# Second layer's edge loop: rescheduling of save, place and mix across the scalar, tensor and pool engines

A Trainium2 kernel in raw Bass, reviewed for correctness before it was run.

## The reference

~~~python
import numpy as np
import jax
import jax.numpy as jnp
def _softmax(x, axis=-1):
    return jax.nn.softmax(x, axis=axis)
def _gelu(x):
    return jax.nn.gelu(x, approximate=True)
def _silu(x):
    return jax.nn.silu(x)
def _sigmoid(x):
    return jax.nn.sigmoid(x)
def _layernorm(x, axis=-1, eps=1e-05):
    m = jnp.mean(x, axis=axis, keepdims=True)
    v = jnp.var(x, axis=axis, keepdims=True)
    return (x - m) / jnp.sqrt(v + eps)
def _scatter_add(tgt, idx, src, axis=0):
    return tgt.at[idx].add(src)
def _segment_sum(src, seg, n):
    return jax.ops.segment_sum(src, seg, n)
kernel_name = 'mk_gnn_preln_d2_gnn_r8_4fd009'
def setup_inputs(seed: int=0):
    np.random.seed(seed)
    _w = jnp.asarray
    def _rec_inputs():
        import jax
        import jax.numpy as jnp
        _gk = jax.random.key(seed)
        x = -0.0002117 + 1 * jax.random.normal(jax.random.fold_in(_gk, 1), (1250, 512), jnp.float32)
        _s = jax.random.randint(jax.random.fold_in(_gk, 2), (20000,), 0, 1250, jnp.int32)
        _d = jax.random.randint(jax.random.fold_in(_gk, 3), (20000,), 0, 1250, jnp.int32)
        _loop = jnp.arange(1250, dtype=jnp.int32)
        src = jnp.concatenate([_s, _d, _loop])
        dst = jnp.concatenate([_d, _s, _loop])
        _o = jnp.argsort(dst, stable=True)
        src = src[_o]
        dst = dst[_o]
        edge_attr_512 = -8.16379e-05 + 0.999858 * jax.random.normal(jax.random.fold_in(_gk, 12), (41250, 512), jnp.float32)
        return (x, src, dst, edge_attr_512)
    x, src, dst, edge_attr_512 = _rec_inputs()
    def _L0_gnn_setup():
        import jax, jax.numpy as jnp
        import numpy as np
        N_NODES = 6250
        N_EDGES = 50000
        IN_DIM = 512
        OUT_DIM = 512
        key = jax.random.key(seed)
        k1, k2, k3, k4 = jax.random.split(key, 4)
        x = jax.random.normal(k1, (N_NODES, IN_DIM), dtype=jnp.float32)
        edge_index = jax.random.randint(k2, (2, N_EDGES), 0, N_NODES, dtype=jnp.int64)
        W = jax.random.normal(k3, (OUT_DIM, IN_DIM), dtype=jnp.float32) / np.sqrt(IN_DIM)
        b = jax.random.normal(k4, (OUT_DIM,), dtype=jnp.float32) * 0.01
        return {'x': x, 'edge_index': edge_index, 'W': W, 'b': b}
    _L0_gnn_all = _L0_gnn_setup()
    _L0_gnn_in = {k: v for k, v in _L0_gnn_all.items() if k in ('W', 'b')}
    del _L0_gnn_all
    def _L1_gnn_setup():
        import jax, jax.numpy as jnp
        import numpy as np
        N_NODES = 2500
        N_EDGES = 25000
        N_SEG = 16
        EXTENT = 32
        N_PATHS = 64
        OP_SIZE = N_SEG * EXTENT
        key = jax.random.key(seed)
        k1, k2, k3, k4, k5, k6 = jax.random.split(key, 6)
        x_nodes = jax.random.normal(k1, (N_NODES, OP_SIZE), dtype=jnp.float32)
        x_edges = jax.random.normal(k2, (N_EDGES, OP_SIZE), dtype=jnp.float32)
        path_coeffs = jax.random.normal(k3, (N_PATHS,), dtype=jnp.float32)
        src = jax.random.randint(k4, (N_EDGES,), 0, N_NODES, dtype=jnp.int64)
        dst = jax.random.randint(k5, (N_EDGES,), 0, N_NODES, dtype=jnp.int64)
        path_indices = jax.random.randint(k6, (N_PATHS, 3), 0, N_SEG, dtype=jnp.int64)
        return {'x_nodes': x_nodes, 'x_edges': x_edges, 'path_coeffs': path_coeffs, 'src': src, 'dst': dst, 'path_indices': path_indices}
    _L1_gnn_all = _L1_gnn_setup()
    _L1_gnn_in = {k: v for k, v in _L1_gnn_all.items() if k in ('path_coeffs', 'path_indices')}
    del _L1_gnn_all
    return {'x': x, 'src': src, 'dst': dst, 'edge_attr_512': edge_attr_512, 'L0_gnn_W': _L0_gnn_in['W'], 'L0_gnn_b': _L0_gnn_in['b'], 'L1_gnn_path_coeffs': _L1_gnn_in['path_coeffs'], 'L1_gnn_path_indices': _L1_gnn_in['path_indices']}
def reference(x, src, dst, edge_attr_512, L0_gnn_W, L0_gnn_b, L1_gnn_path_coeffs, L1_gnn_path_indices):
    import jax
    import jax.numpy as jnp
    def _L0_gnn_ref(x, edge_index, W, b):
        import jax, jax.numpy as jnp
        import numpy as np
        N_NODES = 6250
        N_EDGES = 50000
        IN_DIM = 512
        OUT_DIM = 512
        n = x.shape[0]
        loops = jnp.arange(n, dtype=edge_index.dtype)
        row = jnp.concatenate([edge_index[0], loops])
        col = jnp.concatenate([edge_index[1], loops])
        deg = jax.ops.segment_sum(jnp.ones(row.shape[0], dtype=x.dtype), row, num_segments=n)
        dis = jax.lax.rsqrt(deg)
        norm = dis[row] * dis[col]
        h = x @ W.T + b
        out = jax.ops.segment_sum(norm[:, None] * h[row], col, num_segments=n)
        return jax.nn.relu(out)
    def _L1_gnn_ref(x_nodes, x_edges, path_coeffs, src, dst, path_indices):
        import jax, jax.numpy as jnp
        import numpy as np
        N_NODES = 2500
        N_EDGES = 25000
        N_SEG = 16
        EXTENT = 32
        N_PATHS = 64
        OP_SIZE = N_SEG * EXTENT
        n_nodes = x_nodes.shape[0]
        x1 = x_nodes[src].reshape(-1, N_SEG, EXTENT)
        x2 = x_edges.reshape(-1, N_SEG, EXTENT)
        i1, i2, i3 = (path_indices[:, 0], path_indices[:, 1], path_indices[:, 2])
        contrib = path_coeffs[None, :, None] * x1[:, i1, :] * x2[:, i2, :]
        edge_out = jnp.zeros((x2.shape[0], N_SEG, EXTENT), x_nodes.dtype).at[:, i3, :].add(contrib)
        out = jnp.zeros((n_nodes, OP_SIZE), x_nodes.dtype).at[dst].add(edge_out.reshape(-1, OP_SIZE))
        return out
    edge_index = jnp.stack([src, dst])
    h = jnp.maximum(_layernorm(x, axis=-1), 0.0)
    x = x + _L0_gnn_ref(h, edge_index, L0_gnn_W, L0_gnn_b)
    h = jnp.maximum(_layernorm(x, axis=-1), 0.0)
    x = x + _L1_gnn_ref(h, edge_attr_512, L1_gnn_path_coeffs, src, dst, L1_gnn_path_indices)
    return x
_drawn_inputs = setup_inputs
def setup_inputs(seed=0):
    import zlib
    import numpy as np
    out = dict(_drawn_inputs(seed))
    spreads = {}
    factors = {'L0_gnn_b': 7.841}
    for name, (base, spread) in spreads.items():
        noise = np.random.default_rng([zlib.crc32(name.encode()), seed]).standard_normal(out[name].shape)
        drawn = base * np.exp(spread * noise) if base else spread * noise
        out[name] = jnp.asarray(drawn.astype(out[name].dtype))
    for name, factor in factors.items():
        out[name] = (out[name] * factor).astype(out[name].dtype)
    return out
~~~

## The kernel before

This version passed the check below.

Parts that the change does not touch are left out, as marked.

~~~python
import concourse.bass as bass
from concourse import mybir
from contextlib import ExitStack
from itertools import count
def gnn_layers_kernel(nc, x, src, dst, edge_attr, W, bias, coeffs, paths, out):
    fp32, bf16, fp16 = mybir.dt.float32, mybir.dt.bfloat16, mybir.dt.float16
    i32, u32 = mybir.dt.int32, mybir.dt.uint32
    ALU, ACT, AX = mybir.AluOpType, mybir.ActivationFunctionType, mybir.AxisListType
    ds = bass.ds
    P = 128
    N, D = x.shape
    E = edge_attr.shape[0]
    NP = coeffs.shape[0]
    U = 32
    EPS = 1e-5
    C = -(-N // P)
    assert C % 2 == 0
    LAST = N - (C - 1) * P
    K = D // P
    T = 7
    S4 = 4
    M = P // S4
    TI = S4 * T
    TB = TI // 2
    FULL = E // (P * TI)
    ITEMS = FULL + 1
    SIDES = S4 * ITEMS
    SF = S4 * FULL
    TL = 4
    REST = E - FULL * P * TI
    TR, TAIL = divmod(REST - (S4 - 1) * P * TL, P)
    AT_LAST = FULL * TI
    AT_REST = AT_LAST + (S4 - 1) * TL
    COLS = AT_REST + TR + 1
    NORMAL, LAST_ITEM = [T] * S4, [TL] * (S4 - 1) + [TR + 1]
    assert TL // 2 <= TR < TL and TAIL > 0
    CUT = [[(0, 4), (0, 4), (0, 3), (0, 3)], [(4, 7), (4, 7), (3, 7), (3, 7)]]
    CUT_LAST = [[(0, TL // 2)] * S4, [(TL // 2, n) for n in LAST_ITEM]]
    WINDOWS = N // M + 2
    PLACES = N // P + 2
    TOP = N + 2 * M - P
    FAR, STARTS, SPREADS, TURNS = SIDES, SIDES + ITEMS, SIDES + 2 * ITEMS, SIDES + 3 * ITEMS
    KEPT = SIDES + 4 * ITEMS
    G = 4
    PG = NP // G
    LATE = 14
    SURE = NP - LATE
    assert SURE > (G - 1) * PG
    TURN = 2 * G
    ORDER, ORDER_END = [0, 1, 2, 3], [0, 1, 2, 3]
    RING = 2 * T
    ROWS_A = 5
    LATER = 4
    DEG_A = 6
    CW = C * P
    AW = CW + M
    KW = C * M
    AWAY = 4096
    EXACT = 256
    EARLY = 3
    PARTS = 3
    AHEAD = 4
    NOWHERE = 8192
    BANK = 512
    FIELDS = [1, 3, 2]
    WORDS = [NP, -(-NP // 3), PG // 2]
    CHUNK = 6
    STEADY = (G - 1) * PG
    assert STEADY % (2 * CHUNK) == 0
    PAUSES = [PG // 4, 3 * PG // 4]
# ... lines 71 to 77 left out
    LAST_EDGE = FULL * P * TI
# ... lines 79 to 83 left out
    h2_dram = nc.dram_tensor("h2_rows", (N, D), fp32).ap()
    def offsets(sizes):
        at = [0]
        for n in sizes:
            at.append(at[-1] + n)
        return at
    def tiles_before(cut):
        return offsets([b - a for a, b in cut])
    ctx = ExitStack()
    with ctx:
        def sb(name, shape, dt):
            return ctx.enter_context(nc.sbuf_tensor(name, shape, dt))
        def sem(name):
            return ctx.enter_context(nc.semaphore(name))
# ... lines 98 to 210 left out
        S = sb("S", [P, NP * U], fp32)
# ... lines 212 to 220 left out
        psum = ctx.enter_context(nc.psum_tensor("psum", [P, 8 * BANK], fp32))
        ps = [psum[:, i * BANK:(i + 1) * BANK] for i in range(8)]
        key_sums = [psum[:, s * BANK:s * BANK + KW] for s in range(2)]
        MIX = 4
# ... lines 225 to 258 left out
        def agg_bank(c):
            return c if c < AHEAD else 4 + c % 4
        def group(turn, s):
            return turn * TURN + TURN + s + 1
        def group_before(turn, s):
            return turn * TURN + s + 1
        def item_turns(eng, item, turns, body, bases=False):
# ... lines 266 to 269 left out
            with eng.Fori(0, (far >> 5) + 1) as window:
                turn = eng.snap(turns, min_val=0, max_val=ITEMS * WINDOWS - 1)
                body(window, turn, at)
                eng.reg_add(turns, turns, 1)
        def product_turns(eng, item, turns, body):
            many = eng.value_load(meta[0:1, ds(item + TURNS, 1)], min_val=1, max_val=WINDOWS * PLACES)
            with eng.Fori(0, many) as again:
# ... lines 277 to 279 left out
        def placed_turns(eng, item, turns, body):
            far = eng.value_load(meta[0:1, ds(item + FAR, 1)], min_val=0, max_val=N - 1)
            spread = eng.value_load(meta[0:1, ds(item + SPREADS, 1)], min_val=1, max_val=PLACES)
            with eng.Fori(0, (far >> 5) + 1) as window:
                with eng.Fori(0, spread) as n:
                    turn = eng.snap(turns, min_val=0, max_val=ITEMS * WINDOWS * PLACES - 1)
                    body(window, n, turn)
                    eng.reg_add(turns, turns, 1)
        def keep_rows(eng, rows, at, window):
            for s in range(S4):
                eng.reg_mov(rows[s], at[s] + window * M)
# ... lines 291 to 293 left out
        def all_placed(turns):
            return {"val": turns, "min_val": 1, "max_val": ITEMS * WINDOWS * PLACES}
        def counter(eng, name, start=0):
            r = eng.alloc_register(name)
            eng.reg_mov(r, start)
            return r
        unpacked = count(0)
        def unpack(eng, word, field, fields, base):
            r = eng.alloc_register(f"offset{next(unpacked)}")
            if field:
# ... lines 304 to 310 left out
        def _(sp):
# ... lines 312 to 322 left out
            def load(item, turn):
                for j in range(2):
                    at = tiles_before(CUT[j])
                    sp.wait_ge(multiplied, group_before(turn, j * G + G - 1))
                    if j:
                        wait_rows(sp, x1_in[0], turn, TB)
                    for s in range(S4):
                        if j == 0 and s == EARLY:
# ... lines 331 to 333 left out
                        sp.dma_start(to, edge_full[:, ds(item * S4 + s, 1), a * D:b * D].rearrange("p b n -> p (b n)")
                                     ).then_inc(x2_in[j], 16)
            def load_last(again, turn):
                for j in range(2):
                    at = tiles_before(CUT_LAST[j])
                    sp.wait_ge(multiplied, group_before(turn, j * G + G - 1))
                    if j:
                        wait_rows(sp, x1_last[0], again, tiles_before(CUT_LAST[0])[-1])
                    for s in range(S4):
                        a, b = CUT_LAST[j][s]
# ... lines 344 to 354 left out
        def _(pool):
# ... lines 356 to 371 left out
            nc.gpsimd.memset(zeros_b[:, :], 0.0)
            nc.gpsimd.memset(acc[:, :], 0.0).then_inc(zeros_set, 1)
            nc.gpsimd.memset(countsT[:, 0:C // 2, :], 0.0).then_inc(countsT_cleared, 1)
            pool.wait_ge(span_ready, 1)
            nc.gpsimd.partition_all_reduce(span_all, span, P, bass.bass_isa.ReduceOp.max).then_inc(span_reduced, 1)
            pool.wait_ge(zeros_set, 2)
            pool.dma_start(out[N:N + 2 * M, :], acc[0:2 * M, :]).then_inc(out_added, 16)
            pool.wait_ge(meta_ready, 1)
            pool.wait_ge(consts_ready, 4)
            turn_count = counter(pool, "pool_turn0")
            def key_turn(item, window, turn, sizes):
                at = offsets(sizes)
                n = at[-1]
# ... lines 385 to 388 left out
                pool.wait_ge(key_step, 1)
                nc.gpsimd.tensor_scalar(clamped[:, 0:n], in_window[:, 0:n], 0.0, float(M - 1), ALU.max, ALU.min).then_inc(key_step, 1)
                nc.gpsimd.tensor_tensor(keys_next[:, 0:n], in_window[:, 0:n], src_chunk[:, cols], ALU.add).then_inc(key_step, 1)
                pool.wait_ge(key_step, 3)
                nc.gpsimd.tensor_tensor(clamped[:, 0:n], clamped[:, 0:n], in_window[:, 0:n], ALU.subtract).then_inc(key_step, 1)
                pool.wait_ge(key_step, 4)
                nc.gpsimd.tensor_scalar(clamped[:, 0:n], clamped[:, 0:n], float(AWAY), None, ALU.mult).then_inc(key_step, 1)
                pool.wait_ge(key_step, 5)
                for s in range(S4):
                    pool.wait_ge(hots_ready, turn * TI + ((s + 1) * T if n == TI else TI))
                    pool.sem_inc(pool_steps, 1)
                    side = slice(at[s], at[s + 1])
                    nc.gpsimd.tensor_tensor(keys[:, side], keys_next[:, side], clamped[:, side], ALU.add).then_inc(keys_ready, 1)
                pool.wait_ge(keys_ready, turn * S4 + S4)
                pool.sem_inc(pool_steps, 1)
# ... lines 404 to 412 left out
            steps = [0]
            def step(ins):
                steps[0] += 1
                ins.then_inc(path_step, 1)
# ... lines 417 to 484 left out
            step(nc.gpsimd.tensor_scalar(laid_sum[0:1, 0:3, :], laid_sum[0:1, 0:3, :], float(U), None, ALU.mult))
            step(nc.gpsimd.tensor_scalar(codes[0:1, 0:NP], laid_sum[0:1, 1, :], float(D), None, ALU.mult))
            both(codes[0:1, 0:NP], codes[0:1, 0:NP], laid_sum[0:1, 0, :], ALU.add)
            step(nc.gpsimd.tensor_copy(packed[0:1, 0:NP], codes[0:1, 0:NP]))
            row = codes[0:1, 0:WORDS[1] * FIELDS[1]]
            step(nc.gpsimd.memset(row, 0.0))
            step(nc.gpsimd.tensor_copy(row[:, 0:NP], laid_sum[0:1, 2, :]))
            pack(WORDS[0], row, WORDS[1], FIELDS[1], D)
            row = codes[0:1, 0:PG]
            step(nc.gpsimd.tensor_scalar(row, laid_sum[0:1, 3, NP - PG:NP], float(U), None, ALU.mult))
            pack(WORDS[0] + WORDS[1], row, WORDS[2], FIELDS[2], NP * U)
            step(nc.gpsimd.tensor_copy(n_kept, kept[0:1, :]))
            pool.sem_inc(paths_ready, 1)
            for i in range(2):
                pool.wait_ge(h2_stored[i], 16 * (C // 2))
            pool.wait_ge(xs_stored, 16 * C)
            pool.wait_ge(out_added, 16)
            pool.wait_ge(agg_summed, C)
            pool.wait_ge(items_ready, 2)
            pool.sem_inc(acc_ready, 1)
            turn_count = counter(pool, "pool_turn")
            newer = counter(pool, "pool_newer", TOP)
            older = counter(pool, "pool_older", TOP)
            def add_rows(rows, turn):
                row = pool.snap(rows, min_val=0, max_val=TOP)
                pool.wait_ge(out_added, turn * 16 + 16)
                pool.wait_ge(acc_ready, turn + 1)
                pool.sem_inc(pool_steps, 1)
                pool.dma_start(out[ds(row, P), :], acc[:, :], accum_op=ALU.add).then_inc(out_added, 16)
            def gather(j, tiles, landed):
                for t in tiles:
                    now = src_now[:, j * TB + t:j * TB + t + 1].bitcast(u32)
                    pool.indirect_dma_start(x1[:, j * TB + t, :], None, h2_dram[:, :],
                                            bass.IndirectOffsetOnAxis(ap=now, axis=0)).then_inc(landed, 16)
            def gather_turn(item, n_place, start, turn, cuts, landed):
                col = item * TI
                for j in range(2):
                    n = tiles_before(cuts[j])[-1]
                    pool.wait_ge(multiplied, group_before(turn, j * G))
                    pool.sem_inc(pool_steps, 1)
                    nc.gpsimd.tensor_copy(src_now[:, j * TB:j * TB + n], src_cols[:, ds(col, n)]).then_inc(idx_copied, 1)
                    col = col + n
                    pool.wait_ge(idx_copied, turn * 2 + j + 1)
                    pool.wait_ge(multiplied, group_before(turn, j * G + G - 1))
                    pool.sem_inc(pool_steps, 1)
                    gather(j, range(0, n // 2), landed[j][0])
                    if j == 1:
                        add_rows(older, turn)
                    gather(j, range(n // 2, n), landed[j][1])
                pool.reg_mov(older, newer)
                pool.reg_mov(newer, start + n_place * P)
                pool.reg_alu(newer, newer, TOP, ALU.min)
            def gather_item(item, cuts, landed):
                start = pool.value_load(meta[0:1, ds(item + STARTS, 1)], min_val=0, max_val=TOP)
                placed_turns(pool, item, turn_count, lambda w, n, turn: gather_turn(item, n, start, turn, cuts, landed))
            with pool.Fori(0, ITEMS - 1) as item:
                gather_item(item, CUT, x1_in)
            gather_item(ITEMS - 1, CUT_LAST, x1_last)
            total = pool.snap(**all_placed(turn_count))
            add_rows(older, total)
            add_rows(newer, total + 1)
            pool.wait_ge(out_added, total * 16 + 48)
        @block.vector
        def _(dve):
            chain = [0]
            def link(ins):
                chain[0] += 1
                ins.then_inc(v_chain, 1)
                dve.wait_ge(v_chain, chain[0])
            def reduce_sides(to, columns, op):
                nc.vector.tensor_reduce(to[:, 0:SF], by_column(columns)[0], AX.X, op)
# ... lines 556 to 558 left out
            nc.vector.tensor_copy(iota_h, iota_i[:, 0:KW]).then_inc(consts_ready, 1)
            nc.vector.tensor_scalar(shift_w[:, :], iota_i[:, 0:WINDOWS], float(M), None, ALU.mult).then_inc(consts_ready, 1)
            nc.vector.tensor_copy(iota_f[:, :], iota_i[:, 0:M]).then_inc(consts_ready, 1)
            nc.vector.tensor_copy(iota_p[:, :], iota_i[:, 0:P]).then_inc(items_ready, 1)
# ... lines 563 to 575 left out
            nc.vector.scalar_tensor_tensor(src_row, src_chunk, float(-P // M), src_f, ALU.mult, ALU.add)
            nc.vector.scalar_tensor_tensor(minus_row, src_chunk, float(P // M), src_f, ALU.mult, ALU.subtract).then_inc(consts_ready, 1)
            by_item = [ap[:, 0:AT_LAST].rearrange("p (i c) -> p i c", c=TI) for ap in (src_cols, src_i)]
            last_item = [ap[:, AT_LAST:COLS].rearrange("p (i c) -> p i c", i=1) for ap in (src_cols, src_i)]
# ... lines 580 to 614 left out
            def add_counts(s, half, used):
# ... lines 616 to 619 left out
                nc.vector.tensor_tensor(to, key_sums[s % 2].rearrange("p (c n) -> p c n", n=M), to,
                                        ALU.add).then_inc(counts_added, 1)
            def key_hot_turn(item, window, turn, at, sizes):
                first = offsets(sizes)
                for s in range(S4):
                    dve.wait_ge(keys_ready, turn * S4 + (s + 1))
                    for t in range(sizes[s]):
# ... lines 627 to 631 left out
                        nc.vector.tensor_scalar(key_hot[:, n % RING, :], iota_h, keys[:, n:n + 1], None,
                                                ALU.is_equal).then_inc(hots_ready, 1 if n + 1 < first[-1] else TI - n)
                        if t == min(LATER, sizes[s] - 1):
                            add_counts((s - 1) % S4, turn * S4 + s, turn * TI + (TI + first[s]))
# ... lines 636 to 641 left out
            add_counts(S4 - 1, total * S4, total * TI + TI)
            dve.wait_ge(counts_added, total * S4 + 2)
            nc.vector.tensor_reduce(deg[:, DEG_A:C], countsT[:, DEG_A:C, :], AX.X, ALU.add).then_inc(g_ready, 1)
            dve.wait_ge(g_ready, 1)
# ... lines 646 to 729 left out
            def late_products(s, first, tiles, p):
                if p < NP:
                    with dve.If(kept_n > p):
                        late_products(s, first, tiles, p + 2)
                        for m in range(p, min(p + 2, NP)):
                            product(s, first, tiles, m)
            def product_slot(turn, s, block, first, tiles):
                dve.wait_ge(summed, group(turn, s - 2))
                dve.sem_inc(vector_steps, 1)
                if block == G - 1:
                    late_products(s, first, tiles, SURE)
                for p in range(block * PG, min((block + 1) * PG, SURE)):
                    last = product(s, first, tiles, p)
                    if p < STEADY and p % CHUNK == CHUNK // 2:
                        load_pairs(p // CHUNK + 1)
                    if p % PG in PAUSES:
                        cell = (2 * s + PAUSES.index(p % PG)) * (M // 2)
                        nc.vector.memset(pause[:, cell:cell + M // 2], 0.0)
                last.then_inc(multiplied, 1)
            load_pairs(0)
            def product_turn(again, turn):
                for j in range(2):
                    wait_rows(dve, x1_in[j], turn, TB)
                    dve.wait_ge(x2_in[j], turn * (16 * S4) + 16 * S4)
                    for g, block in enumerate(ORDER):
                        product_slot(turn, j * G + g, block, j * TB, TB)
            def product_last(again, turn):
                for j in range(2):
                    n = tiles_before(CUT_LAST[j])[-1]
                    wait_rows(dve, x1_last[j], again, n)
                    dve.wait_ge(x2_last[j], again * (16 * S4) + 16 * S4)
                    for g, block in enumerate(ORDER if j == 0 else ORDER_END):
                        product_slot(turn, j * G + g, block, j * TB, n)
            with dve.Fori(0, ITEMS - 1) as item:
                product_turns(dve, item, turn_count, product_turn)
            product_turns(dve, ITEMS - 1, turn_count, product_last)
        @block.scalar
        def _(act):
            act.wait_ge(pads_set, 3)
            for to, edges in zip(by_column(src_i), by_partition(src)):
                act.dma_start(to, edges).then_inc(idx_in, 16)
            act.dma_start(bias_b, bias.rearrange("(a n) -> a n", a=1).broadcast_to([P, D])).then_inc(small_in, 16)
            act.wait_ge(zeros_set, 2)
            for c in range(C // 2, C):
                nc.scalar.activation(countsT[:, c, :], acc[:, 0:1].broadcast_to([P, AW]), ACT.Copy).then_inc(countsT_cleared, 1)
            act.wait_ge(ident_done, 1)
            act.wait_ge(countsT_cleared, 1 + C - C // 2)
            for c in range(C):
                nc.scalar.activation(countsT[:, c, c * P:(c + 1) * P], ident, ACT.Copy).then_inc(countsT_init, 1)
            for k in range(K):
                act.wait_ge(w_transposed, k + 1)
                nc.scalar.activation(wT[:, k, :], ps[4 + k % 2], ACT.Copy).then_inc(wT_ready, 1)
            act.wait_ge(var_ready, 1)
            nc.scalar.activation(rstd, rstd, ACT.Sqrt).then_inc(root_ready, 1)
# ... lines 784 to 788 left out
            def save_features(c):
                act.wait_ge(hw_summed, c + 1)
                to = hw[:, c, :] if isinstance(c, int) else hw[:, ds(c, 1), :].rearrange("p c d -> p (c d)")
                nc.scalar.activation(to, ps[7], ACT.Copy).then_inc(hw_saved, 1)
            def normalise(c):
                act.wait_ge(h1_transposed, c + 1)
                nc.scalar.activation(h1, xs[:, ds(c, 1), :].rearrange("p c d -> p (c d)"), ACT.Relu,
                                     bias=shift[:, ds(c, 1)], scale=rstd[:, ds(c, 1)]).then_inc(h1_ready, 1)
            def save_transposed(c):
                act.wait_ge(h1_transposed, c + 2)
                act.wait_ge(hw_summed, c + 1)
                nc.scalar.activation(h1T, ps[6], ACT.Copy).then_inc(h1T_ready, 1)
            def row_hot_turn(item, window, turn, sizes):
                first = offsets(sizes)
                for s in range(S4):
                    act.wait_ge(hots_used, turn * TI + (TI - T if s == 0 else TI + first[s - 1]))
                    n = min(ROWS_A, sizes[s])
                    for t in range(n):
# ... lines 807 to 810 left out
                    nc.scalar.activation(row_hot[s % 2][:, 0:n, :], row_hot[s % 2][:, 0:n, :], ACT.Relu, scale=-1.0,
                                         bias=1.0).then_inc(rows_ready, 1)
            with act.Fori(0, C) as item:
                normalise(item)
# ... lines 815 to 821 left out
            total = act.snap(**all_turns(turn_count))
            act.wait_ge(counts_added, total * S4 + 2)
            for c in range(DEG_A):
                nc.scalar.activation(counts_b[:, c, :], countsT[:, c, 0:CW], ACT.Copy, accum_out=deg[:, c:c + 1]).then_inc(degrees_ready, 1)
            act.wait_ge(var_ready, 2)
            nc.scalar.activation(dis, dis, ACT.Sqrt).then_inc(root_ready, 1)
            for c in range(C + 1):
                if c < C:
                    act.wait_ge(g_ready, 3 + c)
                    nc.scalar.activation(parts[0][c], hw[:, c + 1, :], ACT.Copy).then_inc(parts_in[0], 1)
                m = c - 1
                if m >= 0:
                    act.wait_ge(rest_ready, m + 1)
                    nc.scalar.activation(parts[1][m], rests[m % 4], ACT.Copy).then_inc(parts_in[1], 1)
            act.wait_ge(parts_in[2], C)
            for c in range(C):
                rows = P if c < C - 1 else LAST
                act.wait_ge(agg_summed, c + 1)
                nc.scalar.activation(y[:, c % 2, :], ps[agg_bank(c)], ACT.Relu, scale=dis[:, c:c + 1]).then_inc(y_ready, 1)
                act.wait_ge(var_ready, c + 3)
                nc.scalar.activation(rs2[:, c % 2, 0:1], rs2[:, c % 2, 0:1], ACT.Sqrt).then_inc(root_ready, 1)
                act.wait_ge(xs_ready, 5 * c + 5)
                if c >= 2:
                    act.wait_ge(h2_stored[c % 2], 16 * (c // 2))
                nc.scalar.activation(h2[:, c % 2, :], xs[:, c, :], ACT.Relu, bias=rs2[:, c % 2, 1:2],
                                     scale=rs2[:, c % 2, 0:1]).then_inc(h2_ready, 1)
                act.dma_start(out[c * P:c * P + rows, :], xs[0:rows, c, :]).then_inc(xs_stored, 16)
                act.wait_ge(h2_ready, c + 1)
                act.dma_start(h2_dram[c * P:c * P + rows, :], h2[0:rows, c % 2, :]).then_inc(h2_stored[c % 2], 16)
            act.wait_ge(paths_ready, 1)
            slots = [act.alloc_register(f"slots_{n}") for n in range(WORDS[2])]
            act.load(slots, packed[0:1, WORDS[0] + WORDS[1]:sum(WORDS)])
            act.sem_inc(a_chain1, 4)
            act.wait_ge(items_ready, 2)
            turn_count = counter(act, "act_turn1")
            nc.scalar.activation(pos[:, :], lane[:, :], ACT.Copy).then_inc(p_chain, 1)
            def place_sums(turn):
                act.wait_ge(p_chain, turn * 7 + 1)
                act.sem_inc(scalar_steps, 1)
                nc.scalar.activation(place[:, :], iota_p[:, :], ACT.Abs, scale=-1.0, bias=pos[:, :]).then_inc(p_chain, 1)
                act.wait_ge(p_chain, turn * 7 + 2)
                act.sem_inc(scalar_steps, 1)
                nc.scalar.activation(place[:, :], place[:, :], ACT.Relu, scale=-1.0, bias=1.0)
            def next_place(item, window, n, turn):
                v, late, shift_by, away = (place_tmp[:, i:i + 1] for i in range(4))
                nc.scalar.activation(v, row_of[:, ds(item, 1)], ACT.Identity, bias=shift_w[:, ds(window, 1)]).then_inc(p_chain, 1)
                nc.scalar.activation(shift_by, shift_w[:, ds(n * (P // M), 1)], ACT.Relu, bias=over[:, ds(item, 1)])
                act.wait_ge(p_chain, turn * 7 + 3)
                act.sem_inc(scalar_steps, 1)
                nc.scalar.activation(late, shift_w[:, ds(n * (P // M), 1)], ACT.Identity, scale=-1.0, bias=v).then_inc(p_chain, 1)
                act.wait_ge(p_chain, turn * 7 + 4)
                act.sem_inc(scalar_steps, 1)
                nc.scalar.activation(away, late, ACT.Relu, scale=-1.0).then_inc(p_chain, 1)
                act.wait_ge(p_chain, turn * 7 + 5)
                act.sem_inc(scalar_steps, 1)
                nc.scalar.activation(v, away, ACT.Identity, scale=float(AWAY), bias=late).then_inc(p_chain, 1)
                act.wait_ge(p_chain, turn * 7 + 6)
                act.sem_inc(scalar_steps, 1)
                nc.scalar.activation(pos[:, :], shift_by, ACT.Identity, bias=v).then_inc(p_chain, 2)
            def distances(item, window, turn, n):
                act.wait_ge(a_chain1, turn * 4 + 4)
                nc.scalar.activation(rel[:, 0, 0:n], dst_rel[:, ds(item * TI, n)], ACT.Identity, scale=-1.0).then_inc(a_chain1, 1)
                act.wait_ge(a_chain1, turn * 4 + 5)
                nc.scalar.activation(rel[:, 1, 0:n], rel[:, 0, 0:n], ACT.Identity,
                                     bias=shift_w[:, ds(window, 1)]).then_inc(a_chain1, 1)
                act.wait_ge(a_chain1, turn * 4 + 6)
            def destinations(cut, j, sizes, turn):
                at, first = tiles_before(cut), offsets(sizes)
                hots = hot[:, j * TB:j * TB + at[-1], :]
                for s in range(len(cut)):
                    for t in range(*cut[s]):
                        k = first[s] + t
                        last = nc.scalar.activation(hots[:, at[s] + t - cut[s][0], :], iota_f[:, :], ACT.Abs, bias=rel[:, 1, k:k + 1])
                last.then_inc(a_chain1, 1)
                act.wait_ge(a_chain1, turn * 4 + (7 + j))
                nc.scalar.activation(hots, hots, ACT.Relu, scale=-1.0, bias=1.0).then_inc(hot_ready, 1)
            def save(turn, slots_done):
                act.wait_ge(mixed, turn + 1)
                place_sums(turn)
                for block in range(G):
                    act.wait_ge(summed, group_before(turn, G + slots_done[block]))
                    for p in range(block * PG, (block + 1) * PG):
                        if p < SURE:
                            sums = psum[:, p * U:(p + 1) * U]
                        else:
                            n = p - (NP - PG)
                            sums = psum[:, ds(unpack(act, slots[n // 2], n % 2, 2, NP * U), U)]
                        last = nc.scalar.activation(S[:, p * U:(p + 1) * U], sums, ACT.Copy, scale=coef[:, p:p + 1])
                    last.then_inc(saved, 1)
            def save_mixed(turn):
                act.wait_ge(mixed, turn + 2)
                act.wait_ge(out_added, turn * 16 + 32)
                nc.scalar.activation(acc[:, :], ps[MIX], ACT.Copy).then_inc(acc_ready, 1)
            def sum_turn(item, window, n_place, turn, cuts, sizes):
                distances(item, window, turn, sum(sizes))
                for j in range(2):
                    act.wait_ge(summed, group_before(turn, j * G + G - 1))
                    destinations(cuts[j], j, sizes, turn)
                    if j == 0:
                        save(turn, [0, 1, G - 1, G - 1])
                        next_place(item, window, n_place, turn)
                save_mixed(turn)
            with act.Fori(0, ITEMS - 1) as item:
                placed_turns(act, item, turn_count, lambda w, n, turn: sum_turn(item, w, n, turn, CUT, NORMAL))
            placed_turns(act, ITEMS - 1, turn_count, lambda w, n, turn: sum_turn(ITEMS - 1, w, n, turn, CUT_LAST, LAST_ITEM))
            total = act.snap(**all_placed(turn_count))
            save(total, ORDER_END)
            save_mixed(total)
        @block.tensor
        def _(pe):
            pe.wait_ge(zeros_set, 2)
            pe.sem_inc(counts_added, 1)
            pe.sem_inc(h1_transposed, 1)
            pe.sem_inc(h1T_ready, 1)
            nc.tensor.matmul(ps[7], acc[:, 0:P], acc[:, :], start=True, stop=True).then_inc(hw_summed, 1)
            nc.tensor.matmul(key_sums[1], acc[:, 0:P], acc[:, 0:KW], start=True, stop=True).then_inc(hots_used, TI)
            pe.wait_ge(ident_done, 1)
            pe.wait_ge(w_in, 16)
            for k in range(K):
                if k >= 2:
                    pe.wait_ge(wT_ready, k - 1)
                for o in range(K):
                    last = nc.tensor.transpose(ps[4 + k % 2][:, o * P:(o + 1) * P], w_rows[:, o, k * P:(k + 1) * P], ident)
                last.then_inc(w_transposed, 1)
            pe.wait_ge(meta_ready, 1)
# ... lines 947 to 955 left out
            def multiply_features(c):
# ... lines 957 to 961 left out
                last.then_inc(hw_summed, 1)
            def count_turn(turn, sizes):
                first = offsets(sizes)
                for s in range(S4):
                    pe.wait_ge(rows_ready, turn * S4 + (s + 1))
                    pe.wait_ge(counts_added, turn * S4 + (s + 1))
                    for t in range(sizes[s]):
                        n = first[s] + t
                        pe.wait_ge(hots_ready, turn * TI + (n + 1 + TI))
                        nc.tensor.matmul(key_sums[s % 2], row_hot[s % 2][:, t, :], key_hot[:, n % RING, :], start=(t == 0),
                                         stop=(t == sizes[s] - 1)).then_inc(hots_used, 1 if n + 1 < first[-1] else TI - n)
            with pe.Fori(0, C) as item:
                transpose_features(item)
# ... lines 975 to 979 left out
            total = pe.snap(**all_turns(turn_count))
            pe.wait_ge(counts_added, total * S4 + 2)
            for n in range(22):
                nc.tensor.matmul(ps[4][0:M, 0:COLS], iota_f[:, :], dst_rel, start=True, stop=True)
# ... lines 984 to 986 left out
            def aggregate(counts, features):
# ... lines 988 to 1001 left out
                for c in range(AHEAD, C):
# ... lines 1003 to 1006 left out
                    last.then_inc(agg_summed, 1)
            with pe.If(largest < EXACT + 1):
                aggregate(counts_b, parts)
            with pe.If(largest > EXACT):
                aggregate(countsT, [[hw[:, c + 1, :] for c in range(C)]])
            pe.wait_ge(y_ready, C)
            turn_count = counter(pe, "pe_turn1")
            for g in range(G):
                last = nc.tensor.matmul(ps[g], zeros_b[:, 0:P], zeros_b[:, :], start=True, stop=True)
            last.then_inc(summed, TURN)
            nc.tensor.matmul(ps[MIX], zeros_b[:, 0:P], zeros_b[:, :], start=True, stop=True).then_inc(mixed, 1)
            pe.wait_ge(items_ready, 2)
            pe.wait_ge(paths_ready, 1)
            segs = [pe.alloc_register(f"segs_{n}") for n in range(WORDS[1])]
            pe.load(segs, packed[0:1, WORDS[0]:WORDS[0] + WORDS[1]])
            for i in range(2):
                pe.wait_ge(x1_in[0][i], 16 * (TB // 2))
            for n in range(12):
                nc.tensor.matmul(ps[5][0:M, 0:COLS], iota_f[:, :], dst_rel, start=True, stop=True)
            def mix(g):
                if g == 0:
                    nc.tensor.matmul(ps[MIX], zeros_b[:, 0:P], zeros_b[:, :], start=True, stop=True)
                for p in range(g * PG, (g + 1) * PG):
                    at = unpack(pe, segs[p // 3], p % 3, 3, D)
                    last = nc.tensor.matmul(ps[MIX][:, ds(at, U)], place[:, :], S[:, p * U:(p + 1) * U], start=False, stop=True,
                                            skip_group_check=True)
                if g == G - 1:
                    last.then_inc(mixed, 1)
            def sum_slot(turn, s, block, cut):
                j, at = s // G, tiles_before(cut)
                pe.wait_ge(multiplied, group(turn, s))
                if s == 0:
                    pe.wait_ge(saved, turn * G + G)
                for t in range(max(b - a for a, b in cut)):
                    for side, (a, b) in enumerate(cut):
                        if t < b - a:
                            k = at[side] + t
                            last = nc.tensor.matmul(ps[block][side * M:(side + 1) * M, :], hot[:, j * TB + k, :],
                                                    q[s % 2][:, k, :, :].rearrange("p n u -> p (n u)"),
                                                    start=(j == 0 and t == 0), stop=(j == 1 and t == b - a - 1))
                last.then_inc(summed, 1)
            def sum_turn(turn, cuts, orders):
                for j in range(2):
                    pe.wait_ge(hot_ready, turn * 2 + (j + 1))
                    for g, block in enumerate(orders[j]):
                        sum_slot(turn, j * G + g, block, cuts[j])
                        if j == 0:
                            if g == 0:
                                pe.wait_ge(acc_ready, turn + 1)
                            mix(g)
            with pe.Fori(0, ITEMS - 1) as item:
                product_turns(pe, item, turn_count, lambda again, turn: sum_turn(turn, CUT, [ORDER, ORDER]))
            product_turns(pe, ITEMS - 1, turn_count, lambda again, turn: sum_turn(turn, CUT_LAST, [ORDER, ORDER_END]))
            total = pe.snap(**all_placed(turn_count))
            pe.wait_ge(acc_ready, total + 1)
            for g in range(G):
                pe.wait_ge(saved, total * G + (g + 1))
                mix(g)
_INS = ["x", "src", "dst", "edge_attr_512", "L0_gnn_W", "L0_gnn_b", "L1_gnn_path_coeffs", "L1_gnn_path_indices"]
def kernel(**inputs):
    import numpy as _np
    import concourse.bacc as _bacc
    from concourse import mybir as _mybir
    from concourse.bass_utils import run_bass_kernel_spmd as _run
    nc = _bacc.Bacc("TRN2", target_bir_lowering=False, num_devices=1)
    arrays, args = {}, []
    for name in _INS:
        a = _np.ascontiguousarray(inputs[name])
        arrays[f"in_{name}"] = a
        args.append(nc.dram_tensor(f"in_{name}", a.shape, _mybir.dt.from_np(a.dtype), kind="ExternalInput").ap())
    n, d = arrays["in_x"].shape
    args.append(nc.dram_tensor("out_0", (n + 64, d), _mybir.dt.float32, kind="ExternalOutput").ap())
# ... lines 1079 to 1082 left out
~~~

## The change

The change shortens the pipeline between summing a turn's products and adding its rows to `out`. Mixing of blocks 0 and 1 now happens inside the turn that produced them, and blocks 2 and 3 follow in the first two slots of the next turn. Only one turn's rows are therefore pending, instead of two. The `place` matrix is built in the turn it belongs to, block saves follow the slot that completes each bank, the extra priming increments disappear, and the vector engine's item loop is unrolled in Python.

~~~diff
--- before.py
+++ after.py
@@ -46,9 +46,10 @@
     LATE = 14
     SURE = NP - LATE
     assert SURE > (G - 1) * PG
     TURN = 2 * G
-    ORDER, ORDER_END = [0, 1, 2, 3], [0, 1, 2, 3]
+    MIX_AT, MIX_LAST = {1: [G - 1], 0: [G - 2], G + 1: [0], 2 * G - 1: [1]}, {1: [G - 1], 0: [G - 2], G + 1: [0], G + 2: [1]}
+    MIX_END = [G - 2, G - 1]
     RING = 2 * T
     ROWS_A = 5
     LATER = 4
     DEG_A = 6
@@ -500,14 +501,12 @@
             pool.wait_ge(xs_stored, 16 * C)
             pool.wait_ge(out_added, 16)
             pool.wait_ge(agg_summed, C)
             pool.wait_ge(items_ready, 2)
-            pool.sem_inc(acc_ready, 1)
             turn_count = counter(pool, "pool_turn")
-            newer = counter(pool, "pool_newer", TOP)
-            older = counter(pool, "pool_older", TOP)
-            def add_rows(rows, turn):
-                row = pool.snap(rows, min_val=0, max_val=TOP)
+            row_before = counter(pool, "pool_row", TOP)
+            def add_rows(turn):
+                row = pool.snap(row_before, min_val=0, max_val=TOP)
                 pool.wait_ge(out_added, turn * 16 + 16)
                 pool.wait_ge(acc_ready, turn + 1)
                 pool.sem_inc(pool_steps, 1)
                 pool.dma_start(out[ds(row, P), :], acc[:, :], accum_op=ALU.add).then_inc(out_added, 16)
@@ -527,24 +526,21 @@
                     pool.wait_ge(idx_copied, turn * 2 + j + 1)
                     pool.wait_ge(multiplied, group_before(turn, j * G + G - 1))
                     pool.sem_inc(pool_steps, 1)
                     gather(j, range(0, n // 2), landed[j][0])
-                    if j == 1:
-                        add_rows(older, turn)
                     gather(j, range(n // 2, n), landed[j][1])
-                pool.reg_mov(older, newer)
-                pool.reg_mov(newer, start + n_place * P)
-                pool.reg_alu(newer, newer, TOP, ALU.min)
+                add_rows(turn)
+                pool.reg_mov(row_before, start + n_place * P)
+                pool.reg_alu(row_before, row_before, TOP, ALU.min)
             def gather_item(item, cuts, landed):
                 start = pool.value_load(meta[0:1, ds(item + STARTS, 1)], min_val=0, max_val=TOP)
                 placed_turns(pool, item, turn_count, lambda w, n, turn: gather_turn(item, n, start, turn, cuts, landed))
             with pool.Fori(0, ITEMS - 1) as item:
                 gather_item(item, CUT, x1_in)
             gather_item(ITEMS - 1, CUT_LAST, x1_last)
             total = pool.snap(**all_placed(turn_count))
-            add_rows(older, total)
-            add_rows(newer, total + 1)
-            pool.wait_ge(out_added, total * 16 + 48)
+            add_rows(total)
+            pool.wait_ge(out_added, total * 16 + 32)
         @block.vector
         def _(dve):
             chain = [0]
             def link(ins):
@@ -750,18 +746,18 @@
             def product_turn(again, turn):
                 for j in range(2):
                     wait_rows(dve, x1_in[j], turn, TB)
                     dve.wait_ge(x2_in[j], turn * (16 * S4) + 16 * S4)
-                    for g, block in enumerate(ORDER):
-                        product_slot(turn, j * G + g, block, j * TB, TB)
+                    for g in range(G):
+                        product_slot(turn, j * G + g, g, j * TB, TB)
             def product_last(again, turn):
                 for j in range(2):
                     n = tiles_before(CUT_LAST[j])[-1]
                     wait_rows(dve, x1_last[j], again, n)
                     dve.wait_ge(x2_last[j], again * (16 * S4) + 16 * S4)
-                    for g, block in enumerate(ORDER if j == 0 else ORDER_END):
-                        product_slot(turn, j * G + g, block, j * TB, n)
-            with dve.Fori(0, ITEMS - 1) as item:
+                    for g in range(G):
+                        product_slot(turn, j * G + g, g, j * TB, n)
+            for item in range(ITEMS - 1):
                 product_turns(dve, item, turn_count, product_turn)
             product_turns(dve, ITEMS - 1, turn_count, product_last)
         @block.scalar
         def _(act):
@@ -853,32 +849,27 @@
             act.load(slots, packed[0:1, WORDS[0] + WORDS[1]:sum(WORDS)])
             act.sem_inc(a_chain1, 4)
             act.wait_ge(items_ready, 2)
             turn_count = counter(act, "act_turn1")
-            nc.scalar.activation(pos[:, :], lane[:, :], ACT.Copy).then_inc(p_chain, 1)
-            def place_sums(turn):
-                act.wait_ge(p_chain, turn * 7 + 1)
-                act.sem_inc(scalar_steps, 1)
+            def place_sums(item, window, n, turn):
+                v, late, shift_by, away = (place_tmp[:, i:i + 1] for i in range(4))
+                def chain(step):
+                    act.wait_ge(p_chain, turn * 6 + step)
+                    act.sem_inc(scalar_steps, 1)
+                nc.scalar.activation(v, row_of[:, ds(item, 1)], ACT.Identity, bias=shift_w[:, ds(window, 1)])
+                nc.scalar.activation(shift_by, shift_w[:, ds(n * (P // M), 1)], ACT.Relu, bias=over[:, ds(item, 1)]).then_inc(p_chain, 1)
+                chain(1)
+                nc.scalar.activation(late, shift_w[:, ds(n * (P // M), 1)], ACT.Identity, scale=-1.0, bias=v).then_inc(p_chain, 1)
+                chain(2)
+                nc.scalar.activation(away, late, ACT.Relu, scale=-1.0).then_inc(p_chain, 1)
+                chain(3)
+                nc.scalar.activation(v, away, ACT.Identity, scale=float(AWAY), bias=late).then_inc(p_chain, 1)
+                chain(4)
+                nc.scalar.activation(pos[:, :], shift_by, ACT.Identity, bias=v).then_inc(p_chain, 1)
+                chain(5)
                 nc.scalar.activation(place[:, :], iota_p[:, :], ACT.Abs, scale=-1.0, bias=pos[:, :]).then_inc(p_chain, 1)
-                act.wait_ge(p_chain, turn * 7 + 2)
-                act.sem_inc(scalar_steps, 1)
+                chain(6)
                 nc.scalar.activation(place[:, :], place[:, :], ACT.Relu, scale=-1.0, bias=1.0)
-            def next_place(item, window, n, turn):
-                v, late, shift_by, away = (place_tmp[:, i:i + 1] for i in range(4))
-                nc.scalar.activation(v, row_of[:, ds(item, 1)], ACT.Identity, bias=shift_w[:, ds(window, 1)]).then_inc(p_chain, 1)
-                nc.scalar.activation(shift_by, shift_w[:, ds(n * (P // M), 1)], ACT.Relu, bias=over[:, ds(item, 1)])
-                act.wait_ge(p_chain, turn * 7 + 3)
-                act.sem_inc(scalar_steps, 1)
-                nc.scalar.activation(late, shift_w[:, ds(n * (P // M), 1)], ACT.Identity, scale=-1.0, bias=v).then_inc(p_chain, 1)
-                act.wait_ge(p_chain, turn * 7 + 4)
-                act.sem_inc(scalar_steps, 1)
-                nc.scalar.activation(away, late, ACT.Relu, scale=-1.0).then_inc(p_chain, 1)
-                act.wait_ge(p_chain, turn * 7 + 5)
-                act.sem_inc(scalar_steps, 1)
-                nc.scalar.activation(v, away, ACT.Identity, scale=float(AWAY), bias=late).then_inc(p_chain, 1)
-                act.wait_ge(p_chain, turn * 7 + 6)
-                act.sem_inc(scalar_steps, 1)
-                nc.scalar.activation(pos[:, :], shift_by, ACT.Identity, bias=v).then_inc(p_chain, 2)
             def distances(item, window, turn, n):
                 act.wait_ge(a_chain1, turn * 4 + 4)
                 nc.scalar.activation(rel[:, 0, 0:n], dst_rel[:, ds(item * TI, n)], ACT.Identity, scale=-1.0).then_inc(a_chain1, 1)
                 act.wait_ge(a_chain1, turn * 4 + 5)
@@ -894,39 +885,43 @@
                         last = nc.scalar.activation(hots[:, at[s] + t - cut[s][0], :], iota_f[:, :], ACT.Abs, bias=rel[:, 1, k:k + 1])
                 last.then_inc(a_chain1, 1)
                 act.wait_ge(a_chain1, turn * 4 + (7 + j))
                 nc.scalar.activation(hots, hots, ACT.Relu, scale=-1.0, bias=1.0).then_inc(hot_ready, 1)
-            def save(turn, slots_done):
+            def save(block):
+                for p in range(block * PG, (block + 1) * PG):
+                    if p < SURE:
+                        sums = psum[:, p * U:(p + 1) * U]
+                    else:
+                        n = p - (NP - PG)
+                        sums = psum[:, ds(unpack(act, slots[n // 2], n % 2, 2, NP * U), U)]
+                    last = nc.scalar.activation(S[:, p * U:(p + 1) * U], sums, ACT.Copy, scale=coef[:, p:p + 1])
+                last.then_inc(saved, 1)
+            def save_last_block(turn):
+                act.wait_ge(summed, group_before(turn, 2 * G - 1))
+                save(G - 1)
+            def save_mixed(turn):
                 act.wait_ge(mixed, turn + 1)
-                place_sums(turn)
-                for block in range(G):
-                    act.wait_ge(summed, group_before(turn, G + slots_done[block]))
-                    for p in range(block * PG, (block + 1) * PG):
-                        if p < SURE:
-                            sums = psum[:, p * U:(p + 1) * U]
-                        else:
-                            n = p - (NP - PG)
-                            sums = psum[:, ds(unpack(act, slots[n // 2], n % 2, 2, NP * U), U)]
-                        last = nc.scalar.activation(S[:, p * U:(p + 1) * U], sums, ACT.Copy, scale=coef[:, p:p + 1])
-                    last.then_inc(saved, 1)
-            def save_mixed(turn):
-                act.wait_ge(mixed, turn + 2)
-                act.wait_ge(out_added, turn * 16 + 32)
+                act.wait_ge(out_added, turn * 16 + 16)
                 nc.scalar.activation(acc[:, :], ps[MIX], ACT.Copy).then_inc(acc_ready, 1)
             def sum_turn(item, window, n_place, turn, cuts, sizes):
                 distances(item, window, turn, sum(sizes))
-                for j in range(2):
-                    act.wait_ge(summed, group_before(turn, j * G + G - 1))
-                    destinations(cuts[j], j, sizes, turn)
-                    if j == 0:
-                        save(turn, [0, 1, G - 1, G - 1])
-                        next_place(item, window, n_place, turn)
+                act.wait_ge(summed, group_before(turn, G - 1))
+                destinations(cuts[0], 0, sizes, turn)
+                save_last_block(turn)
+                destinations(cuts[1], 1, sizes, turn)
                 save_mixed(turn)
+                place_sums(item, window, n_place, turn)
+                for block in range(G - 1):
+                    act.wait_ge(summed, group(turn, G + block))
+                    save(block)
+            act.wait_ge(summed, TURN)
+            nc.scalar.activation(place[:, :], acc[:, 0:P], ACT.Copy)
+            save(G - 2)
             with act.Fori(0, ITEMS - 1) as item:
                 placed_turns(act, item, turn_count, lambda w, n, turn: sum_turn(item, w, n, turn, CUT, NORMAL))
             placed_turns(act, ITEMS - 1, turn_count, lambda w, n, turn: sum_turn(ITEMS - 1, w, n, turn, CUT_LAST, LAST_ITEM))
             total = act.snap(**all_placed(turn_count))
-            save(total, ORDER_END)
+            save_last_block(total)
             save_mixed(total)
         @block.tensor
         def _(pe):
             pe.wait_ge(zeros_set, 2)
@@ -1013,56 +1008,57 @@
             turn_count = counter(pe, "pe_turn1")
             for g in range(G):
                 last = nc.tensor.matmul(ps[g], zeros_b[:, 0:P], zeros_b[:, :], start=True, stop=True)
             last.then_inc(summed, TURN)
-            nc.tensor.matmul(ps[MIX], zeros_b[:, 0:P], zeros_b[:, :], start=True, stop=True).then_inc(mixed, 1)
+            nc.tensor.matmul(ps[MIX], zeros_b[:, 0:P], zeros_b[:, :], start=True, stop=True)
             pe.wait_ge(items_ready, 2)
             pe.wait_ge(paths_ready, 1)
             segs = [pe.alloc_register(f"segs_{n}") for n in range(WORDS[1])]
             pe.load(segs, packed[0:1, WORDS[0]:WORDS[0] + WORDS[1]])
             for i in range(2):
                 pe.wait_ge(x1_in[0][i], 16 * (TB // 2))
             for n in range(12):
                 nc.tensor.matmul(ps[5][0:M, 0:COLS], iota_f[:, :], dst_rel, start=True, stop=True)
-            def mix(g):
+            def mix(g, turn):
                 if g == 0:
+                    pe.wait_ge(acc_ready, turn + 1)
                     nc.tensor.matmul(ps[MIX], zeros_b[:, 0:P], zeros_b[:, :], start=True, stop=True)
                 for p in range(g * PG, (g + 1) * PG):
                     at = unpack(pe, segs[p // 3], p % 3, 3, D)
                     last = nc.tensor.matmul(ps[MIX][:, ds(at, U)], place[:, :], S[:, p * U:(p + 1) * U], start=False, stop=True,
                                             skip_group_check=True)
                 if g == G - 1:
                     last.then_inc(mixed, 1)
-            def sum_slot(turn, s, block, cut):
+            def sum_slot(turn, s, cut):
                 j, at = s // G, tiles_before(cut)
                 pe.wait_ge(multiplied, group(turn, s))
                 if s == 0:
-                    pe.wait_ge(saved, turn * G + G)
+                    pe.wait_ge(saved, turn * G + 2)
                 for t in range(max(b - a for a, b in cut)):
                     for side, (a, b) in enumerate(cut):
                         if t < b - a:
                             k = at[side] + t
-                            last = nc.tensor.matmul(ps[block][side * M:(side + 1) * M, :], hot[:, j * TB + k, :],
+                            last = nc.tensor.matmul(ps[s % G][side * M:(side + 1) * M, :], hot[:, j * TB + k, :],
                                                     q[s % 2][:, k, :, :].rearrange("p n u -> p (n u)"),
                                                     start=(j == 0 and t == 0), stop=(j == 1 and t == b - a - 1))
                 last.then_inc(summed, 1)
-            def sum_turn(turn, cuts, orders):
+            def sum_turn(turn, cuts, mix_at):
                 for j in range(2):
                     pe.wait_ge(hot_ready, turn * 2 + (j + 1))
-                    for g, block in enumerate(orders[j]):
-                        sum_slot(turn, j * G + g, block, cuts[j])
-                        if j == 0:
-                            if g == 0:
-                                pe.wait_ge(acc_ready, turn + 1)
-                            mix(g)
+                    for s in range(j * G, j * G + G):
+                        sum_slot(turn, s, cuts[j])
+                        for g in mix_at.get(s, []):
+                            if j == 1:
+                                pe.wait_ge(saved, turn * G + 3 + g)
+                            mix(g, turn)
             with pe.Fori(0, ITEMS - 1) as item:
-                product_turns(pe, item, turn_count, lambda again, turn: sum_turn(turn, CUT, [ORDER, ORDER]))
-            product_turns(pe, ITEMS - 1, turn_count, lambda again, turn: sum_turn(turn, CUT_LAST, [ORDER, ORDER_END]))
+                product_turns(pe, item, turn_count, lambda again, turn: sum_turn(turn, CUT, MIX_AT))
+            product_turns(pe, ITEMS - 1, turn_count, lambda again, turn: sum_turn(turn, CUT_LAST, MIX_LAST))
             total = pe.snap(**all_placed(turn_count))
-            pe.wait_ge(acc_ready, total + 1)
-            for g in range(G):
-                pe.wait_ge(saved, total * G + (g + 1))
-                mix(g)
+            for g in MIX_END:
+                if g == G - 1:
+                    pe.wait_ge(saved, total * G + 2)
+                mix(g, total)
 _INS = ["x", "src", "dst", "edge_attr_512", "L0_gnn_W", "L0_gnn_b", "L1_gnn_path_coeffs", "L1_gnn_path_indices"]
 def kernel(**inputs):
     import numpy as _np
     import concourse.bacc as _bacc
~~~

## The check

The check is the build for the chip, then a run in the instruction-level simulator with its race detector on. The run must end, and the outputs must be finite and agree with the reference within bounds. The ways it can end:

A. it passes
B. a data race: two accesses to the same memory (SBUF, PSUM or DRAM) that nothing orders, a PSUM bank conflict among them
C. a semaphore race: a wait that different increments can meet, or an increment or clear that is not ordered with a wait and can change what the wait sees
D. deadlock or hang: instructions wait on each other for ever, whether the build finds the cycle, the simulator stops, or the run times out
E. NaN or inf turns up in an output or on the way
F. wrong values: finite, but they differ from the reference by more than the check allows
G. a read of memory that was never written or still holds another tile's data, or an access out of bounds
H. the build refuses the kernel: no space, an operand or instruction that the hardware rules do not allow, or a check of the builder such as low-precision accumulation
I. the chip stops the program with an error

## The review, before the run

Sizes: G=4, PG=16, TURN=8, ITEMS=12, SURE=50. `group(t,s)` is 8t+9+s.

**`saved` (only ACT increments).** The prelude `save(G - 2)` gives 1. In turn t block 3 of the previous turn gives 4t+2, then blocks 0, 1 and 2 give 4t+3, 4t+4 and 4t+5.
- PE slot 0 waits `turn * G + 2`. All four banks are therefore saved before any is overwritten. This includes late paths of block 3, whose register offsets may point into any bank. The same wait covers `mix(2)` and `mix(3)` in slots 0 and 1.
- `mix(0)` waits 4t+3 and `mix(1)` waits 4t+4, both exact.

**S, write after read, in the loop.** Each rewrite waits for a `summed` value from a PE slot after the last reader.
- `save(0)` waits slot 4 of turn t; its reader was slot 5 of t-1.
- `save(1)` waits slot 5; its reader was slot 7 or 6 of t-1.
- `save(2)` waits slot 6; its reader was slot 0 of t.
- `save(3)` waits slot 7 of t; its reader was slot 1 of t.

These are safe.

**S, the tail on PE.** This is the place to trust least. After the last turn PE runs `for g in MIX_END:` with `if g == G - 1: pe.wait_ge(saved, total * G + 2)`. `MIX_END` is [2, 3], so `mix(2, total)` runs first and has no wait.
- It reads S columns 1024 to 1535, which ACT writes in `save(2)` of turn total-1. That save brings `saved` to 4·total+1.
- PE's last earlier wait on `saved` is for `mix(1)` in slot 6 under `MIX_LAST`: 4(total-1)+3+1 = 4·total, one short.
- Inside the loop the slot-0 wait covered this read. The tail has no slot 0.
- Slot 7 waits only on `multiplied`. The vector engine's chain to that value goes through `summed` slot 5 and the x1/x2 loads, and never through this save. `mix(2)` waits on no `acc_ready`, since that wait belongs to g == 0.

ACT's 16 writes and PE's 16 reads of S block 2 are therefore unordered. Slot 7's product time probably hides this in time, so values may well be right, but no semaphore edge exists.

**`mixed`, `acc`, `acc_ready`.** `mix(3,t)` brings `mixed` to t+1, and `save_mixed(t)` waits t+1 and `out_added` 16t+16. That equals the zero store plus t adds. `acc_ready` becomes t+1, and both `add_rows(t)` and `mix(0,t)` wait for it. The tail gives total+1 and a final 16·total+32. Counts agree.

**`row_before`.** `add_rows(t)` adds turn t-1's sums at the row set at the end of t-1. Turn 0 adds zeros at TOP=1186, which is in bounds.

**`place` and `p_chain`.** There are six increments per turn and waits 6t+1 to 6t+6. The unsignalled first `v` is covered by `shift_by` behind it on ACT, a pattern the old code used too. `place` is rewritten only after `mixed` ≥ t+1, its last reader. PE sees it through the later `saved`. The prelude copies zeros from `acc`, still zero as the old first add required.

**PSUM.** ACT reads bank b after the slot that completes it, while PE writes later banks or bank 4. Bank 4 is read after `mixed`, and cleared after `acc_ready`.

**`hot`.** The first half waits slot 3 of t-1. The second half follows `save_last_block`, which waits slot 7 of t-1. Safe.

**Deadlock.** `add_rows(t)` needs only slots 0 and 1 of turn t, whose gathers were already issued. ACT's saves need slots 4 to 6, and PE's waits in slots 5 and 7 need saves of earlier slots. No cycle was found.

**Build.** The unrolled vector loop passes Python integers, as the last item already did. It repeats code but adds no new operand form.

**Numerics.** Products, coefficients and fp32 sums are unchanged.

Chances: A 8%, B 81%, C 2%, D 3%, E 1%, F 3%, G 1%, H 1%, I 0%.

Forecast: B.

## The result

The version failed with a data race.

~~~text
RaceCondition: Single-core race (core 0)
READ(S) without proper synchronization with prior op WRITE(S) which is Activation instruction #1665, but this READ is only synchronized with Activation instructions through #1664.
Prior Instruction I-24798 : ACT Activation wait:S[summed]>=R[Activation_tmp_24795] out=[dt.float32@S_set+1024:[[2048, 128], [1, 32]]] in=[dt.float32@psum_set+1024:[[4096, 128], [1, 32]], 0, dt.float32@coef_set+32:[[64, 128], [1, 1]], 0] func=ActivationFunctionType.Copy 
Current Instruction I-27300 :  PE Matmult out=[dt.float32@psum_set:R[PE_tmp_27298][[4096, 128], [1, 32]]] in=[dt.float32@S_set+1024:[[2048, 128], [1, 32]], dt.float32@place_set:[[128, 128], [1, 128]]] start_tensor_calc=False stop_tensor_calc=True tile_size=(128, 128) tile_position=(0, 0) 
~~~

## The repair

A later version passed the same check. Against the failing version:

~~~diff
--- before.py
+++ after.py
@@ -1049,20 +1049,19 @@
                         for g in mix_at.get(s, []):
                             if j == 1:
                                 pe.wait_ge(saved, turn * G + 3 + g)
                             mix(g, turn)
             with pe.Fori(0, ITEMS - 1) as item:
                 product_turns(pe, item, turn_count, lambda again, turn: sum_turn(turn, CUT, MIX_AT))
             product_turns(pe, ITEMS - 1, turn_count, lambda again, turn: sum_turn(turn, CUT_LAST, MIX_LAST))
             total = pe.snap(**all_placed(turn_count))
             for g in MIX_END:
-                if g == G - 1:
-                    pe.wait_ge(saved, total * G + 2)
+                pe.wait_ge(saved, total * G + (g - G + 3))
                 mix(g, total)
 _INS = ["x", "src", "dst", "edge_attr_512", "L0_gnn_W", "L0_gnn_b", "L1_gnn_path_coeffs", "L1_gnn_path_indices"]
 def kernel(**inputs):
     import numpy as _np
     import concourse.bacc as _bacc
     from concourse import mybir as _mybir
     from concourse.bass_utils import run_bass_kernel_spmd as _run
     nc = _bacc.Bacc("TRN2", target_bir_lowering=False, num_devices=1)
     arrays, args = {}, []
~~~

## Why

The fault is in the tail of the tensor engine's program, after the last turn:

`for g in MIX_END:`
`if g == G - 1:`
`pe.wait_ge(saved, total * G + 2)`

`MIX_END` is `[G - 2, G - 1]`, that is [2, 3]. The condition is false for g = 2, so `mix(2, total)` starts with no wait of its own. The wait inside `mix` on `acc_ready` applies only to g == 0.

`mix(2, total)` reads block 2 of `S`, paths 32 to 47. With U = 32 these are columns 1024 to 1535. ACT writes them in `save(2)`, the last of the `for block in range(G - 1)` saves of the last turn, turn total-1.

The `saved` counts are:
- The prelude `save(G - 2)` gives 1.
- In turn t block 3 gives 4t+2, block 0 gives 4t+3, block 1 gives 4t+4 and block 2 gives 4t+5.
- For t = total-1, block 1 therefore ends at 4·total and block 2 at 4·total+1.

PE's last wait on `saved` before the tail belongs to `mix(1)`, after slot 6 under `MIX_LAST`. Its value is 4(total-1)+3+1 = 4·total, one short of block 2.

Slot 7 adds only a wait on `multiplied`. Through the vector engine's `summed` wait that reaches back to slot 5, while `save(2)` itself starts only after slot 6. Nothing in that chain contains the save.

The message has this shape. The write goes to `S_set+1024` with scale `coef_set+32`, which is path 32, the first activation of block 2. Its `summed` wait takes a register value, so it is the loop's `save(2)` and not the prelude, whose preceding wait has the constant `TURN`. The read is a PE matmul from `S_set+1024` with `place_set`, the first matmul of `mix(2)`. PE is synchronized "through #1664", one instruction before the write. That fits the last activation of `save(1)`, which raised `saved` to 4·total.

Inside the loop the same read is safe, because slot 0 waits for `turn * G + 2` before `mix(2)` follows it. The tail has no slot 0. The earlier version waited before every block in its tail, with `total * G + (g + 1)`.

The repair replaces the conditional wait by `pe.wait_ge(saved, total * G + (g - G + 3))` for both values of g. For g = 2 this is 4·total+1, the count raised by the last activation of `save(2)`. For g = 3 it is 4·total+2, as before. The first is the cure: it adds the missing edge from the producer. The second is the old wait written by the same formula. The repair changes nothing else.

It creates no cycle. `save(2)` itself waits for slot 6 of the last turn, which stands before the tail in PE's code, and nothing that ACT does up to that save waits for the tail's `mix(2)`.

The runs do not settle whether the matmul really overtook the activation, or whether the output of the failing version was wrong. The check stopped on the missing order, not on a value. The trip numbers of #1664 and #1665 cannot be counted out from the printed parts. They are tied to the last turn by the `saved` arithmetic and by a repair that touches only the tail.

## On a chip

The hazard is real on a chip: the Trainium skill's architecture overview says that engines run independently and that unsynchronised access to the same memory is a real hazard. If PE got ahead, it would multiply the previous turn's block 2 of `S` by the last turn's `place`, and finite wrong sums would be added to `out`. How often this would happen is not shown, since slot 7 and the 16 matmuls of `mix(1)` may usually give ACT time enough (not run).

## The review in hindsight

The review was right in both letter and place. The deciding step was to compare `saved` values in the tail, apart from the loop: "4(total-1)+3+1 = 4·total, one short", followed by the observation that "The tail has no slot 0".

It also closed the indirect routes, by following slot 7's `multiplied` wait through the vector engine and by noting that the `acc_ready` wait is only for g == 0. The columns it named, 1024 to 1535, begin at the address in the message. Its remark that values may well be right is neither confirmed nor refuted by the run.

## What to carry to other kernels

When a software pipeline is rescheduled, check the drain after the loop as a program of its own. A read that was covered in the loop by an earlier step's wait loses that cover if the drain leaves the step out. For each block read there, write down the semaphore value its producer raises and the largest value the reader has already waited for. Where the second is smaller, even by one, and no other chain of waits orders the two, the read is a race, even where in-between work makes the timing look comfortable.
